# A change to a kernel

A Trainium2 kernel in Tile for eight cores. Each change is traced through the code before it is run; then its result is given, and at the end why.

## The inputs

From the reference program:

~~~python
kernel_name = 'mk_xattn_ffn_d1_seqx_r8_068f8f'
~~~

The reference program's inputs, by name, type and shape, before any split over the cores:

~~~text
x: bfloat16 [8, 128, 512]
ctx_4096: bfloat16 [8, 128, 512]
L0_xattn_Wq: bfloat16 [512, 4096]
L0_xattn_Wk: bfloat16 [512, 512]
L0_xattn_Wv: bfloat16 [512, 512]
L0_xattn_Wo: bfloat16 [4096, 512]
L0_ffn_w_gate: bfloat16 [1376, 512]
L0_ffn_w_up: bfloat16 [1376, 512]
L0_ffn_w_down: bfloat16 [512, 1376]
~~~

## The kernel

This version passes the check below. Parts that the changes do not touch are left out, as marked.

~~~python
from concourse import mybir
from concourse.masks import make_identity
F32 = mybir.dt.float32
BF16 = mybir.dt.bfloat16
U16 = mybir.dt.uint16
I16 = mybir.dt.int16
ALU = mybir.AluOpType
ACTF = mybir.ActivationFunctionType
AX = mybir.AxisListType
H = 512
I_ALL = 1376
IS = I_ALL // 8
NCH = 11
WGU = 4 * 2 * IS
WDC = NCH * 64
QMAX = 65535.0
MAGIC = 12582912.0
EPS = 1e-5
ATT_SCALE = 1.0 / (128.0 ** 0.5)
def input_shard_spec():
    ax = ("core_a", "core_b", "hbm")
    return {
        "x": (ax, None, None),
        "ctx_4096": (ax, None, None),
        "L0_ffn_w_gate": (ax, None),
        "L0_ffn_w_up": (ax, None),
        "L0_ffn_w_down": (ax, None),
    }
def kernel(tc, ins, outs):
    nc = tc.nc
    groups = [list(range(8))]
    out = outs[0]
    with (
        tc.sbuf_pool(name="const", bufs=1) as cst,
        tc.sbuf_pool(name="big", bufs=1) as big,
# ... lines 36 to 42 stand in the diff
        ct = big.tile([128, H], BF16, name="ct")
        wk = big.tile([128, 4, 512], BF16, name="wk")
        wv = big.tile([128, 4, 512], BF16, name="wv")
        wq = [big.tile([128, 4, 1024], BF16, name=f"wq{g}") for g in range(4)]
        wo = [big.tile([128, 8, 512], BF16, name=f"wo{g}") for g in range(4)]
        wgu_n = big.tile([128, 3, 512], BF16, name="wgu_n")
        wd_n = big.tile([128, 768], BF16, name="wd_n")
        nc.vector.memset(wgu_n[:, 2, :], 0.0)
        nc.vector.memset(wd_n[64:128, 608:768], 0.0)
        kview = ins["L0_xattn_Wk"][:, :].rearrange("(c p) n -> p c n", p=128)
        vview = ins["L0_xattn_Wv"][:, :].rearrange("(c p) n -> p c n", p=128)
        qview = ins["L0_xattn_Wq"][:, :].rearrange("(c p) n -> p c n", p=128)
        oview = ins["L0_xattn_Wo"][:, :].rearrange("(h p) n -> p h n", p=128)
        wg_d, wu_d, wd_d = ins["L0_ffn_w_gate"], ins["L0_ffn_w_up"], ins["L0_ffn_w_down"]
        nc.sync.dma_start(out=xt[:], in_=ins["x"][0])
        nc.scalar.dma_start(out=ct[:], in_=ins["ctx_4096"][0])
        nc.sync.dma_start(out=wk[:], in_=kview)
        nc.scalar.dma_start(out=wq[0][:, :, 0:512], in_=qview[:, :, 0:512])
        nc.sync.dma_start(out=wv[:], in_=vview)
        nc.scalar.dma_start(out=wq[0][:, :, 512:1024], in_=qview[:, :, 512:1024])
        nc.sync.dma_start(out=wgu_n[:, 0, :], in_=wg_d[0:128, :])
        nc.sync.dma_start(out=wgu_n[:, 1, :], in_=wu_d[0:128, :])
        nc.sync.dma_start(out=wgu_n[0:44, 2, :], in_=wg_d[128:IS, :])
        nc.sync.dma_start(out=wgu_n[64:108, 2, :], in_=wu_d[128:IS, :])
        nc.sync.dma_start(out=wd_n[0:64, :], in_=wd_d[:, 0:768])
        nc.sync.dma_start(out=wd_n[64:128, 0:608], in_=wd_d[:, 768:I_ALL])
        for g in range(3):
            nc.sync.dma_start(out=wq[g + 1][:], in_=qview[:, :, (g + 1) * 1024:(g + 2) * 1024])
            nc.sync.dma_start(out=wo[g][:], in_=oview[:, g * 8:g * 8 + 8, :])
# ... lines 72 to 93 stand in the diff
            rstd = cst.tile([128, 1], F32, name=f"rstd{tag}")
            nc.vector.bn_stats(st6[:], src)
            nc.vector.bn_aggr(mv[:], st6[:])
            ve = cst.tile([128, 1], F32, name=f"ve{tag}")
            nc.vector.tensor_scalar(ve[:], mv[:, 1:2], EPS, None, ALU.add)
            nc.gpsimd.tensor_tensor(rstd[:], ve[:], nhalf[:], ALU.pow)
# ... lines 100 to 110 stand in the diff
                tc.psum_pool(name="ptr", bufs=2) as ptr,
                tc.psum_pool(name="pmm", bufs=2) as pmm,
                tc.psum_pool(name="psc", bufs=3) as psc,
            ):
                hsT = big.tile([128, 4, 256], BF16, name="hsT")
                tps = ptr.tile([128, 8, 128], BF16, name="tps")
                for c in range(4):
                    nc.tensor.transpose(tps[:, c, :], ct[:, c * 128:(c + 1) * 128], identb[:])
                mv, rstd = ln_stats(xt[:], "a")
                nc.vector.tensor_copy(hsT[:, :, 0:128], tps[:, 0:4, :])
                xn = big.tile([128, H], BF16, name="xn")
                nc.vector.tensor_scalar(xn[:], xt[:], mv[:, 0:1], rstd[:], ALU.subtract, ALU.mult)
                tps = ptr.tile([128, 8, 128], BF16, name="tps")
                for c in range(4):
                    nc.tensor.transpose(tps[:, c, :], xn[:, c * 128:(c + 1) * 128], identb[:])
                nc.vector.tensor_copy(hsT[:, :, 128:256], tps[:, 0:4, :])
                kT = big.tile([128, 4, 256], BF16, name="kT")
                vt = big.tile([128, 2, 512], BF16, name="vt")
                for half in range(2):
                    ps = pmm.tile([128, 512], F32, name="mm")
                    for j in range(2):
                        kvh = half * 2 + j
                        for c in range(4):
                            nc.tensor.matmul(
                                ps[:, j * 256:(j + 1) * 256],
                                lhsT=wk[:, c, kvh * 128:(kvh + 1) * 128],
                                rhs=hsT[:, c, :], start=c == 0, stop=c == 3)
                    nc.scalar.copy(kT[:, half * 2:half * 2 + 2, :].rearrange("p a b -> p (a b)"), ps[:])
                def v_proj(t):
                    ps = pmm.tile([128, 512], F32, name="mm")
                    for c in range(4):
                        nc.tensor.matmul(ps[:], lhsT=hsT[:, c, t * 128:(t + 1) * 128],
                                         rhs=wv[:, c, :], start=c == 0, stop=c == 3)
                    nc.scalar.copy(vt[:, t, :], ps[:])
                acc = pacc.tile([128, 512], F32, name="acc")
                nc.tensor.matmul(acc[:], lhsT=identb[:], rhs=xt[:], start=True, stop=False)
                def q_proj(i):
                    qT = att.tile([128, 4, 128], BF16, name="qT", bufs=3)
                    g, b = divmod(i, 2)
                    ps = pmm.tile([128, 512], F32, name="mm")
                    for j in range(4):
                        hh = b * 4 + j
                        for c in range(4):
                            nc.tensor.matmul(
                                ps[:, j * 128:(j + 1) * 128],
                                lhsT=wq[g][:, c, hh * 128:(hh + 1) * 128],
                                rhs=hsT[:, c, 128:256], start=c == 0, stop=c == 3)
                    nc.scalar.activation(qT[:].rearrange("p a b -> p (a b)"), ps[:], ACTF.Copy, scale=ATT_SCALE)
                    return qT
                def scores(i, qT):
                    g = i // 2
                    P = att.tile([128, 4, 256], BF16, name="P", bufs=3)
                    nm = att.tile([128, 4], F32, name="nm", bufs=3)
                    rs = att.tile([128, 4], F32, name="rs", bufs=3)
                    ri = att.tile([128, 4], F32, name="ri", bufs=3)
                    Pn = att.tile([128, 4, 256], BF16, name="Pn", bufs=3)
                    sss = []
                    for b in range(2):
                        ss = psc.tile([128, 2, 256], F32, name="ss")
                        sss.append(ss)
                        for j in range(2):
                            nc.tensor.matmul(ss[:, j, :], lhsT=qT[:, b * 2 + j, :], rhs=kT[:, g, :],
                                             start=True, stop=True)
                        nc.vector.tensor_reduce(nm[:, b * 2:b * 2 + 2], ss[:], AX.X, ALU.max, negate=True)
                    for b in range(2):
                        for j in range(2):
                            h = b * 2 + j
                            nc.scalar.activation(P[:, h, :], sss[b][:, j, :], ACTF.Exp,
                                                 bias=nm[:, h:h + 1], accum_out=rs[:, h:h + 1])
                    def fin():
                        for b in range(2):
                            nc.vector.reciprocal(ri[:, b * 2:b * 2 + 2], rs[:, b * 2:b * 2 + 2])
                            for j in range(2):
                                h = b * 2 + j
                                nc.gpsimd.tensor_scalar(Pn[:, h, :], P[:, h, :], ri[:, h:h + 1], 1.0,
                                                        ALU.mult, ALU.mult)
                        return Pn
                    return fin
                def p_tr(Pn):
                    tps = ptr.tile([128, 8, 128], BF16, name="tps")
# ... lines 191 to 211 left out
                def quant_a(k, lo, w):
# ... lines 213 to 220 left out
                    q3 = qi[:].rearrange("p (n b) -> p n b", b=32)
                    f3 = wf[:].rearrange("p (n b) -> p n b", b=32)
                    nc.vector.tensor_reduce(am[:], s3, AX.X, ALU.max, apply_absolute_value=True)
                    nc.vector.tensor_scalar(sc[:], am[:], 1.0 / 7.0, 1e-12, ALU.mult, ALU.max)
                    nc.vector.reciprocal(iv[:], sc[:])
                    nc.vector.tensor_tensor(q3, s3, iv[:].unsqueeze(2).broadcast_to([128, nb, 32]), ALU.mult)
                    nc.vector.tensor_scalar(qi[:], qi[:], -8.0, 7.0, ALU.max, ALU.min)
                    nc.gpsimd.tensor_tensor(f3, q3, sc[:].unsqueeze(2).broadcast_to([128, nb, 32]), ALU.mult)
                    qw[k] = wf
                d4 = wsend[:, 0:WGU].rearrange("p (c f) -> p c f", c=4)
                d3 = wsend[:, WGU:].rearrange("p (c f) -> p c f", c=NCH)
                def quant_b(k):
                    wf = qw[k]
                    tps = ptr.tile([128, 8, 128], BF16, name="tps")
                    for c in range(4 if k < 3 else 6):
                        nc.tensor.transpose(tps[:, c, :], wf[:, c * 128:(c + 1) * 128], identb[:])
                    if k < 2:
                        nc.vector.tensor_copy(d4[:, :, k * IS:k * IS + 128], tps[:, 0:4, :])
                    elif k == 2:
                        nc.vector.tensor_copy(d4[:, :, 128:IS], tps[:, 0:4, 0:44])
                        nc.vector.tensor_copy(d4[:, :, IS + 128:2 * IS], tps[:, 0:4, 64:108])
                    else:
                        nc.vector.tensor_copy(d3[:, 0:6, :], tps[:, 0:6, 0:64])
                        nc.vector.tensor_copy(d3[:, 6:11, :], tps[:, 0:5, 64:128])
                qTs, fin, Pn, oT = {}, {}, {}, None
                qTs[0] = q_proj(0)
                v_proj(0)
                fin[0] = scores(0, qTs[0])
                v_proj(1)
                qTs[1] = q_proj(1)
                quant_a(0, 0, 512)
                fin[1] = scores(1, qTs[1])
                Pn[0] = fin[0]()
                quant_a(1, 512, 512)
                for i in range(8):
                    if i + 2 < 8:
                        qTs[i + 2] = q_proj(i + 2)
                    pT = p_tr(Pn[i])
                    if i + 1 < 8:
                        Pn[i + 1] = fin[i + 1]()
                    if oT is not None:
                        wo_mm(i - 1, oT)
                    if i + 2 < 8:
                        fin[i + 2] = scores(i + 2, qTs[i + 2])
                    oT = pv(i, pT)
                    if i < 2:
                        quant_a(i + 2, 1024 if i == 0 else 0, 512 if i == 0 else 768)
                    if i < 2:
                        quant_b(i)
                    if i in (2, 3):
                        quant_b(i)
                    if i == 3:
                        inc_g = cc.remote_dma_broadcast_einops(wall[:], wsend[:], remote_sem=sem_w,
                                                               repeat="R p f -> S p R f")
                wo_mm(7, oT)
                cc.wait_inc(sem_w, inc_g, acquire=[wall[:]])
                x1 = big.tile([128, H], F32, name="x1")
                mv, rstd = ln_stats(acc[:], "b")
                rm = cst.tile([128, 2], F32, name="rm")
                nc.vector.tensor_reduce(rm[:, 0:1], acc[:], AX.X, ALU.max)
                nc.vector.tensor_reduce(rm[:, 1:2], acc[:], AX.X, ALU.min, negate=True)
                st0 = cst.tile([128, 2], F32, name="st0")
                nc.vector.tensor_scalar(st0[:, 0:1], rm[:, 0:1], mv[:, 0:1], rstd[:], ALU.subtract, ALU.mult)
                nc.vector.tensor_scalar(st0[:, 1:2], rm[:, 1:2], mv[:, 0:1], rstd[:], ALU.add, ALU.mult)
                hn = big.tile([128, H], F32, name="hn")
                nc.vector.tensor_scalar(hn[:], acc[:], mv[:, 0:1], rstd[:], ALU.subtract, ALU.mult)
                nc.scalar.copy(x1[:], acc[:])
                wm = pmm.tile([128, 512], F32, name="mm")
                for _ in range(9):
                    nc.tensor.matmul(wm[:], lhsT=identb[:], rhs=wv[:, 0, :], start=True, stop=True)
            with (
                tc.sbuf_pool(name="ffn", bufs=1) as ffn,
                tc.psum_pool(name="pgu", bufs=1, reuse_waits="tile") as pgu,
            ):
                ub = [pgu.tile([128, 512], F32, name=f"ub{r}") for r in range(4)]
                gb = [pgu.tile([128, 512], F32, name=f"gb{r}") for r in range(4)]
                wscr = [3]
                def warm(n, w=512):
                    for _ in range(n):
                        nc.tensor.matmul(ub[wscr[0]][:, 0:w], lhsT=identb[:], rhs=wv[:, 0, 0:w], start=True, stop=True)
                CW = 2 * IS
                def small(n, tag):
                    return ffn.tile([128, n], F32, name=tag)
# ... lines 304 to 312 stand in the diff
                        k, n = self.k, self.n
                        loc = ffn.tile([n, 1], F32, name=f"loc{k}")
                        nc.vector.tensor_reduce(loc[:], self.pt, AX.X, ALU.max)
# ... lines 316 to 331 stand in the diff
                        zq = ffn.tile([128, 1], U16, name=f"zq{k}")
                        nc.vector.reciprocal(rec[:], self.pb[:, 0:1])
                        nc.vector.scalar_tensor_tensor(zq[:], rec[:], floor, self.pb[:, 1:2], ALU.min, ALU.mult)
                        if sign is None:
                            nc.vector.tensor_scalar(inv[:], rec[:], floor, None, ALU.min)
                        else:
                            nc.vector.tensor_scalar(inv[:], rec[:], floor, sign, ALU.min, ALU.mult)
                        nc.vector.tensor_copy(zp[:], zq[:])
                        if neg:
                            nzp = small(1, f"nzp{k}")
                            nc.vector.tensor_scalar(nzp[:], zq[:], -1.0, None, ALU.mult)
                            return inv, zp, nzp
                        return inv, zp
                e0 = Exch(0, 2)
                e0.transpose(st0[:])
                e0.send()
                warm(4)
                e0.gather()
                warm(3)
                inv0, zp0 = e0.params(1e12)
                hq = ffn.tile([128, H], U16, name="hq")
                hb = ffn.tile([128, H], BF16, name="hb")
                hT = ffn.tile([128, 4, 128], BF16, name="hT")
                for hf in range(2):
                    sl = slice(hf * 256, hf * 256 + 256)
                    nc.vector.tensor_scalar(hq[:, sl], hn[:, sl], inv0[:], zp0[:], ALU.mult, ALU.add)
                    nc.vector.tensor_scalar(hb[:, sl], hq[:, sl], zp0[:], None, ALU.subtract)
                    tb = ub[hf][:].bitcast(BF16)
                    for c in range(2):
                        nc.tensor.transpose(tb[:, c * 128:(c + 1) * 128],
                                            hb[:, hf * 256 + c * 128:hf * 256 + (c + 1) * 128], identb[:])
                    nc.scalar.copy(hT[:, 2 * hf:2 * hf + 2, :].rearrange("p a b -> p (a b)"), tb[:, 0:256])
                s0, hsh, F1 = small(1, "s0"), small(1, "hsh"), small(1, "F1")
# ... lines 365 to 497 stand in the diff
                ob = ffn.tile([128, NCH * 128], BF16, name="ob")
                nc.vector.memset(ob[:, I_ALL:], 0.0)
                e3.gather()
                warm(3)
                inv3, zp3 = e3.params(F3[:])
                s3 = small(1, "s3")
                oT2 = ffn.tile([128, NCH, 128], BF16, name="oT2")
                dn = [ub[0][:, 0:256], ub[1][:, 0:256]]
                def down(hf, c):
                    nc.tensor.matmul(dn[hf].rearrange("p (a b) -> p a b", a=4), lhsT=oT2[:, c, :],
                                     rhs=wall[:, 4 * hf:4 * hf + 4, WGU + c * 64:WGU + (c + 1) * 64],
                                     start=c == 0, stop=c == NCH - 1)
# ... lines 510 to 520 stand in the diff
                        nc.tensor.transpose(tb[:, (c - lo) * 128:(c - lo + 1) * 128],
                                            ob[:, c * 128:(c + 1) * 128], identb[:])
                    nc.scalar.copy(oT2[:, lo:hi, :].rearrange("p a b -> p (a b)"), tb[:, 0:(hi - lo) * 128])
# ... lines 524 to 532 stand in the diff
                    sl = slice(hf * 256, hf * 256 + 256)
                    nc.vector.scalar_tensor_tensor(osend[hf][:], dn[hf], s3[:], x1[:, sl], ALU.mult, ALU.add)
                    inc = cc.remote_dma_broadcast_einops(oall[hf][:], osend[hf][:], remote_sem=sem_o[hf],
                                                         repeat="R p f -> S p R f")
                    cc.wait_inc(sem_o[hf], inc, acquire=[oall[hf][:]])
        ov = out[:, :, :].rearrange("r p f -> p r f")
        nc.sync.dma_start(out=ov[:, :, 0:256], in_=oall[0][:])
        nc.scalar.dma_start(out=ov[:, :, 256:512], in_=oall[1][:])
~~~

## The check

Each version is built for the chip and then run in the instruction-level simulator with its race detector on. The run must end, and the outputs must be finite and agree with the reference within bounds. A version can fail by a data race, a semaphore race, a deadlock, NaN or inf, wrong values, a read of memory that it has not written, or a refusal by the build. The simulator fills memory that was never written with NaN and refuses most reads of bytes that still belong to an earlier tile. Tile gives a tile its slot at its first write; tiles of one tag take their slots in the order in which the code first writes them, while other ready work may be reordered; a deadlock over slots is found when the kernel is built. The race detector takes semaphore waits and drains, with what follows from them, as order. Queue order serves between TensorE's matmuls and transposes, except in the row-tile case below; on another engine it does not order a compute instruction's write after an earlier compute instruction's read, whatever the distance. It also counts as data races, when nothing orders them, two engines on one PSUM bank and 32-partition quadrant, reads included; two matmuls from different row tiles of one tiling mode into one bank and quadrant; and two Pool instructions in which different Q7 cores both read or both write the same 16 partitions, the cores being counted from each operand's start partition. A wait on an engine's compute instruction covers its earlier compute instructions. Most reads of SBUF or PSUM bytes last written under another tensor's name are refused, padding included.

## Change 1, to the kernel above

~~~diff
--- before.py
+++ after.py
@@ -36,7 +36,7 @@
     ):
         wsend = big.tile([128, WGU + WDC], BF16, name="wsend")
         wall = big.tile([128, 8, WGU + WDC], BF16, name="wall")
-        rx = [big.tile([n, 9, 1], F32, name=f"rx{i}") for i, n in enumerate((2, 2, 2, 1, 2))]
+        rx = [big.tile([n, 9, 1], F32, name=f"rx{i}") for i, n in enumerate((2, 2, 3, 2))]
         osend = [big.tile([128, H // 2], BF16, name=f"osend{i}") for i in range(2)]
         oall = [big.tile([128, 8, H // 2], BF16, name=f"oall{i}") for i in range(2)]
         xt = big.tile([128, H], BF16, name="xt")
@@ -72,22 +72,19 @@
         nc.sync.dma_start(out=wo[3][:], in_=oview[:, 24:32, :])
         identb = cst.tile([128, 128], BF16, name="identb")
         identf = cst.tile([128, 128], F32, name="identf")
-        ones = cst.tile([2, 128], F32, name="ones")
-        mask2 = cst.tile([2, 2], F32, name="mask2")
-        mask1 = cst.tile([1, 2], F32, name="mask1")
-        vec2 = cst.tile([1, 2], F32, name="vec2")
+        mask2 = cst.tile([2, 3], F32, name="mask2")
+        mask3 = cst.tile([3, 3], F32, name="mask3")
         nhalf = cst.tile([128, 1], F32, name="nhalf")
         make_identity(nc, identb[:])
         make_identity(nc, identf[:])
-        nc.vector.memset(ones[:], 1.0)
         nc.vector.memset(nhalf[:], -0.5)
         for r in rx:
             nc.vector.memset(r[:, 8, :], 0.0)
         nc.vector.memset(mask2[:, 0:1], 1.0 / QMAX)
-        nc.vector.memset(mask1[:, 0:1], 1.0 / QMAX)
-        nc.vector.memset(mask1[:, 1:2], 1.0)
-        nc.vector.memset(vec2[:], 0.0)
         nc.vector.tensor_copy(mask2[:, 1:2], identf[0:2, 1:2])
+        nc.vector.tensor_copy(mask2[:, 2:3], identf[0:2, 0:1])
+        nc.vector.tensor_scalar(mask3[:, 0:1], identf[0:3, 2:3], -1.0 / QMAX, 1.0 / QMAX, ALU.mult, ALU.add)
+        nc.vector.tensor_copy(mask3[:, 1:3], identf[0:3, 1:3])
         def ln_stats(src, tag):
             st6 = cst.tile([128, 6], F32, name=f"st6{tag}")
             mv = cst.tile([128, 2], F32, name=f"mv{tag}")
@@ -100,11 +97,11 @@
             return mv, rstd
         with tc.manual_schedule(), tc.collective(
             replica_groups=groups,
-            sems=8,
+            sems=7,
             shared_outs=[wall[:], *(r[:, 0:8, :] for r in rx), *(o[:] for o in oall)],
         ) as cc:
             sem_w, *sem_x = cc.sems
-            sem_o = sem_x[5:7]
+            sem_o = sem_x[4:6]
             with (
                 tc.sbuf_pool(name="att", bufs=2) as att,
                 tc.psum_pool(name="pacc", bufs=1) as pacc,
@@ -304,9 +301,9 @@
                 class Exch:
                     def __init__(self, k, n):
                         self.k, self.n = k, n
-                        i = (2, 0, 2, 0, 2)[k]
+                        i = (2, 0, 2, 0)[k]
                         self.pt = gb[i][0:n, 344:472]
-                        self.pb = gb[i + 1][:, 344 + 2 * k:346 + 2 * k]
+                        self.pb = gb[i + 1][:, 344 + 4 * k:347 + 4 * k]
                     def transpose(self, st):
                         nc.tensor.transpose(self.pt, st, identf[:])
                     def send(self):
@@ -316,16 +313,12 @@
                         inc = cc.remote_dma_broadcast_einops(rx[k][:, 0:8, :], loc[:], remote_sem=sem_x[k],
                                                              repeat="R p f -> S p R f")
                         cc.wait_inc(sem_x[k], inc, acquire=[rx[k][:, 0:8, :]])
-                    def gather(self, vec=None):
+                    def gather(self):
                         k, n = self.k, self.n
-                        self.gm = ffn.tile([n, 1], F32, name=f"gm{k}")
-                        nc.vector.tensor_reduce(self.gm[:], rx[k][:].rearrange("p a b -> p (a b)"), AX.X, ALU.max)
-                        self.dg = ffn.tile([n, 2], F32, name=f"dg{k}")
-                        if vec is None:
-                            nc.vector.tensor_scalar(self.dg[:], mask2[:], self.gm[:], None, ALU.mult)
-                        else:
-                            nc.vector.scalar_tensor_tensor(self.dg[:], mask1[:], self.gm[:], vec, ALU.mult, ALU.add)
-                        nc.tensor.matmul(self.pb, lhsT=ones[0:n, :], rhs=self.dg[:], start=True, stop=True)
+                        gm = ffn.tile([n, 1], F32, name=f"gm{k}")
+                        nc.vector.tensor_reduce(gm[:], rx[k][:].rearrange("p a b -> p (a b)"), AX.X, ALU.max)
+                        nc.tensor.matmul(self.pb, lhsT=gm[:].broadcast_to([n, 128]),
+                                         rhs=mask2[:] if n == 2 else mask3[:], start=True, stop=True)
                     def params(self, floor, sign=None, neg=False):
                         k = self.k
                         rec, inv, zp = small(1, f"rec{k}"), small(1, f"inv{k}"), small(1, f"zp{k}")
@@ -365,133 +358,141 @@
                 nc.vector.tensor_scalar(s0[:], e0.pb[:, 0:1], 1e-12, None, ALU.max)
                 nc.vector.tensor_scalar(hsh[:], s0[:], 0.5, None, ALU.mult)
                 nc.vector.tensor_scalar(F1[:], s0[:], 1e12, None, ALU.mult)
-                rg, ru = small(8, "rg"), small(8, "ru")
-                st1, stu = small(2, "st1"), small(2, "stu")
+                rg = small(8, "rg")
+                st1, stu, pn = small(2, "st1"), small(3, "stu"), small(3, "pn")
                 rgv = rg[:].rearrange("p (a b) -> p a b", a=2)
-                ruv = ru[:].rearrange("p (a b) -> p a b", a=2)
+                tr = ffn.tile([128, I_ALL], F32, name="tr")
+                t1 = ffn.tile([128, I_ALL], F32, name="t1")
+                junk = ffn.tile([128, CW], BF16, name="junk")
+                ue = ffn.tile([128, I_ALL], BF16, name="ue")
+                qg = ffn.tile([128, I_ALL], U16, name="qg")
+                qu = ffn.tile([128, I_ALL], U16, name="qu")
+                th = ffn.tile([128, I_ALL], F32, name="th")
+                sq = ffn.tile([128, I_ALL], U16, name="sq")
+                pp = ffn.tile([128, I_ALL], F32, name="pp")
+                uf = ffn.tile([128, I_ALL], F32, name="uf")
+                cs = [slice(j * CW, (j + 1) * CW) for j in range(4)]
                 def gu_mm(bank, j, up):
                     for c in range(4):
                         off = c * 2 * IS + up * IS
                         nc.tensor.matmul(bank[:, 0:CW].rearrange("p (a b) -> p a b", a=2), lhsT=hT[:, c, :],
                                          rhs=wall[:, 2 * j:2 * j + 2, off:off + IS], start=c == 0, stop=c == 3)
-                def mx(dst, bank, j):
-                    nc.vector.tensor_reduce(dst[:, 0, j:j + 1], bank[:, 0:CW], AX.X, ALU.max)
-                def mn(dst, bank, j):
-                    nc.vector.tensor_reduce(dst[:, 1, j:j + 1], bank[:, 0:CW], AX.X, ALU.min, negate=True)
+                def raw_sig(j):
+                    nc.scalar.activation(tr[:, cs[j]], gb[j][:, 0:CW], ACTF.Tanh, scale=hsh[:])
+                    nc.gpsimd.tensor_scalar(t1[:, cs[j]], tr[:, cs[j]], 1.0, 1.0, ALU.mult, ALU.add)
+                def u_copy(j):
+                    nc.scalar.copy(ue[:, cs[j]], ub[j][:, 0:CW])
+                def raw_min(j):
+                    nc.vector.tensor_tensor_reduce(junk[:], t1[:, cs[j]], gb[j][:, 0:CW], -1.0,
+                                                   0.0 if j == 0 else pn[:, j - 1:j], ALU.mult, ALU.max,
+                                                   pn[:, j:j + 1] if j < 3 else stu[:, 2:3])
+                def q_gate(j):
+                    nc.scalar.activation(qg[:, cs[j]], gb[j][:, 0:CW], ACTF.Identity, bias=zp1[:], scale=inv1[:])
+                def sig(j):
+                    nc.scalar.activation(th[:, cs[j]], qg[:, cs[j]], ACTF.Tanh, bias=hbias[:], scale=hs[:])
+                    nc.gpsimd.tensor_scalar(sq[:, cs[j]], th[:, cs[j]], 32768.0, 32768.0, ALU.mult, ALU.add)
+                def silu(j):
+                    nc.vector.scalar_tensor_tensor(pp[:, cs[j]], qg[:, cs[j]], zp1[:], sq[:, cs[j]],
+                                                   ALU.subtract, ALU.mult)
+                def u_fold(col, op):
+                    f1 = ffn.tile([128, 688], BF16, name=f"f1{col}")
+                    f2 = ffn.tile([128, 344], BF16, name=f"f2{col}")
+                    f3 = ffn.tile([128, 172], BF16, name=f"f3{col}")
+                    nc.vector.tensor_tensor(f1[:], ue[:, 0:688], ue[:, 688:1376], op)
+                    nc.vector.tensor_tensor(f2[:], f1[:, 0:344], f1[:, 344:688], op)
+                    nc.vector.tensor_tensor(f3[:], f2[:, 0:172], f2[:, 172:344], op)
+                    nc.vector.tensor_reduce(stu[:, col:col + 1], f3[:], AX.X, op, negate=col == 1)
                 for j in range(4):
                     gu_mm(gb[j], j, 0)
-                    mx(rgv, gb[j], j)
-                    mn(rgv, gb[j], j)
+                    nc.vector.tensor_reduce(rgv[:, 0, j:j + 1], gb[j][:, 0:CW], AX.X, ALU.max)
+                    nc.vector.tensor_reduce(rgv[:, 1, j:j + 1], gb[j][:, 0:CW], AX.X, ALU.min, negate=True)
+                    if j < 3:
+                        raw_sig(j)
                 nc.vector.tensor_reduce(st1[:], rgv, AX.X, ALU.max)
+                e1 = Exch(1, 2)
                 gu_mm(ub[0], 0, 1)
-                e1 = Exch(1, 2)
                 gu_mm(ub[1], 1, 1)
                 e1.transpose(st1[:])
                 gu_mm(ub[2], 2, 1)
                 gu_mm(ub[3], 3, 1)
+                u_copy(0)
+                u_copy(1)
+                raw_sig(3)
+                u_copy(2)
+                u_copy(3)
                 e1.send()
-                for j in range(2):
-                    mx(ruv, ub[j], j)
-                    mn(ruv, ub[j], j)
+                raw_min(0)
+                raw_min(1)
                 e1.gather()
-                mx(ruv, ub[2], 2)
+                raw_min(2)
                 inv1, zp1 = e1.params(F1[:])
-                hs, hbias = small(1, "hs"), small(1, "hbias")
+                hs, hbias, cp = small(1, "hs"), small(1, "hbias"), small(1, "cp")
                 nc.vector.tensor_scalar(hs[:], e1.pb[:, 0:1], hsh[:], 0.5e-12, ALU.mult, ALU.max)
                 nc.vector.tensor_scalar(hbias[:], zp1[:], hs[:], -1.0, ALU.mult, ALU.mult)
-                qg = ffn.tile([128, I_ALL], U16, name="qg")
-                qu = ffn.tile([128, I_ALL], U16, name="qu")
-                th = ffn.tile([128, I_ALL], F32, name="th")
-                sq = ffn.tile([128, I_ALL], U16, name="sq")
-                dd = ffn.tile([128, I_ALL], F32, name="dd")
-                pp = ffn.tile([128, I_ALL], F32, name="pp")
-                uf = ffn.tile([128, I_ALL], F32, name="uf")
-                cs = [slice(j * CW, (j + 1) * CW) for j in range(4)]
-                def q_act(dst, bank, j, inv, zp):
-                    nc.scalar.activation(dst[:, cs[j]], bank[:, 0:CW], ACTF.Identity, bias=zp[:], scale=inv[:])
-                def q_dve(dst, bank, j, inv, zp):
-                    nc.vector.tensor_scalar(dst[:, cs[j]], bank[:, 0:CW], inv[:], zp[:], ALU.mult, ALU.add)
-                q_dve(qg, gb[0], 0, inv1, zp1)
-                nzp1 = small(1, "nzp1")
-                nc.vector.tensor_scalar(nzp1[:], zp1[:], -1.0, None, ALU.mult)
-                q_act(qg, gb[1], 1, inv1, zp1)
-                q_act(qg, gb[2], 2, inv1, zp1)
-                q_dve(qg, gb[3], 3, inv1, zp1)
-                r2 = small(4, "r2")
-                st2 = small(1, "st2")
-                for j in (1, 0):
-                    nc.gpsimd.tensor_scalar(dd[:, cs[j]], qg[:, cs[j]], nzp1[:], 1.0, ALU.add, ALU.mult)
-                for j in range(4):
-                    nc.scalar.activation(th[:, cs[j]], qg[:, cs[j]], ACTF.Tanh, bias=hbias[:], scale=hs[:])
-                    nc.gpsimd.tensor_scalar(sq[:, cs[j]], th[:, cs[j]], 32768.0, 32768.0, ALU.mult, ALU.add)
-                def dd_dve(j):
-                    nc.vector.tensor_scalar(dd[:, cs[j]], qg[:, cs[j]], zp1[:], None, ALU.subtract)
-                def pp_dve(j, init, dst):
-                    nc.vector.tensor_tensor_reduce(pp[:, cs[j]], dd[:, cs[j]], sq[:, cs[j]], -1.0, init,
-                                                   ALU.mult, ALU.max, dst)
-                mn(ruv, ub[2], 2)
-                mx(ruv, ub[3], 3)
-                dd_dve(2)
-                pp_dve(0, 0.0, r2[:, 0:1])
-                mn(ruv, ub[3], 3)
-                nc.vector.tensor_reduce(stu[:], ruv, AX.X, ALU.max)
-                eu = Exch(2, 2)
+                qm = ffn.tile([128, 1], U16, name="qm")
+                tm = small(1, "tm")
+                sm = ffn.tile([128, 1], U16, name="sm")
+                pm, mxr = small(1, "pm"), small(1, "mxr")
+                nc.vector.tensor_scalar(qm[:], e1.pb[:, 2:3], inv1[:], zp1[:], ALU.mult, ALU.add)
+                q_gate(0)
+                q_gate(1)
+                sig(0)
+                sig(1)
+                nc.scalar.activation(tm[:], qm[:], ACTF.Tanh, bias=hbias[:], scale=hs[:])
+                q_gate(2)
+                sig(2)
+                q_gate(3)
+                sig(3)
+                raw_min(3)
+                u_fold(0, ALU.max)
+                u_fold(1, ALU.min)
+                eu = Exch(2, 3)
                 eu.transpose(stu[:])
-                pp_dve(1, 0.0, r2[:, 1:2])
-                dd_dve(3)
+                silu(0)
                 eu.send()
-                pp_dve(2, 0.0, r2[:, 2:3])
-                nc.vector.tensor_reduce(r2[:, 3:4], r2[:, 0:3], AX.X, ALU.max)
-                pp_dve(3, r2[:, 3:4], st2[:])
-                e2 = Exch(3, 1)
-                e2.transpose(st2[:])
-                e2.send()
-                qm = ffn.tile([1, 1], U16, name="qm")
-                tm = ffn.tile([1, 1], F32, name="tm")
-                sm = ffn.tile([1, 1], U16, name="sm")
-                pm = ffn.tile([1, 1], F32, name="pm")
-                nc.vector.tensor_scalar(qm[:], e1.gm[0:1, :], inv1[0:1, :], zp1[0:1, :], ALU.mult, ALU.add)
-                nc.scalar.activation(tm[:], qm[:], ACTF.Tanh, bias=hbias[0:1, :], scale=hs[0:1, :])
                 nc.vector.tensor_scalar(sm[:], tm[:], 32768.0, 32768.0, ALU.mult, ALU.add)
-                nc.vector.scalar_tensor_tensor(pm[:], qm[:], zp1[0:1, :], sm[:], ALU.subtract, ALU.mult)
-                nc.vector.tensor_scalar(vec2[:, 0:1], pm[:], 0.0, 1.0 / QMAX, ALU.max, ALU.mult)
-                cp, F2 = small(1, "cp"), small(1, "F2")
                 nc.vector.tensor_scalar(cp[:], hs[:], 2.0 / 65536.0, None, ALU.mult)
-                nc.vector.tensor_scalar(F2[:], cp[:], 1e12, None, ALU.mult)
+                nc.vector.scalar_tensor_tensor(pm[:], qm[:], zp1[:], sm[:], ALU.subtract, ALU.mult)
+                nc.vector.tensor_scalar(mxr[:], pm[:], 0.0, cp[:], ALU.max, ALU.mult)
+                silu(1)
                 eu.gather()
+                silu(2)
+                rr2, s2, rec2, inv2, zp2, nzp2 = (small(1, t) for t in ("rr2", "s2", "rec2", "inv2", "zp2", "nzp2"))
+                zq2 = ffn.tile([128, 1], U16, name="zq2")
+                nc.vector.tensor_scalar(rr2[:], eu.pb[:, 2:3], hsh[:], mxr[:], ALU.mult, ALU.add)
                 invu, zpu, nzpu = eu.params(F1[:], neg=True)
-                su = small(1, "su")
-                nc.vector.tensor_scalar(su[:], eu.pb[:, 0:1], s0[:], 1e-12, ALU.mult, ALU.max)
-                for j in range(4):
-                    q_act(qu, ub[j], j, invu, zpu)
-                    nc.gpsimd.tensor_scalar(uf[:, cs[j]], qu[:, cs[j]], nzpu[:], 1.0, ALU.add, ALU.mult)
-                e2.gather(vec2[:])
-                warm(10)
-                ninv2, zp2, nzp2 = e2.params(F2[:], -1.0, neg=True)
+                nc.vector.tensor_scalar(s2[:], rr2[:], 1.0 / QMAX, 1e-12, ALU.mult, ALU.max)
+                nmr = small(1, "nmr")
+                nc.vector.tensor_scalar(nmr[:], eu.pb[:, 2:3], hsh[:], None, ALU.mult)
+                nc.vector.reciprocal(rec2[:], s2[:])
+                nc.vector.tensor_scalar(qu[:], ue[:], invu[:], zpu[:], ALU.mult, ALU.add)
+                nc.vector.tensor_tensor(zq2[:], nmr[:], rec2[:], ALU.mult)
+                nc.vector.tensor_tensor(inv2[:], rec2[:], cp[:], ALU.mult)
+                nc.vector.tensor_copy(zp2[:], zq2[:])
+                nc.vector.tensor_scalar(nzp2[:], zq2[:], -1.0, None, ALU.mult)
+                silu(3)
+                su, co, F3 = small(1, "su"), small(1, "co"), small(1, "F3")
                 q2 = ffn.tile([128, I_ALL], U16, name="q2")
                 d2 = ffn.tile([128, I_ALL], F32, name="d2")
                 oo = ffn.tile([128, I_ALL], F32, name="oo")
-                nc.vector.tensor_scalar(q2[:, cs[0]], pp[:, cs[0]], ninv2[:], zp2[:], ALU.mult, ALU.add)
-                for j in range(1, 4):
-                    nc.scalar.activation(q2[:, cs[j]], pp[:, cs[j]], ACTF.Identity, bias=zp2[:], scale=ninv2[:])
-                    nc.gpsimd.tensor_scalar(d2[:, cs[j]], q2[:, cs[j]], nzp2[:], 1.0, ALU.add, ALU.mult)
                 r3 = small(8, "r3")
                 r3v = r3[:].rearrange("p (a b) -> p a b", a=2)
                 st3 = small(2, "st3")
-                nc.vector.scalar_tensor_tensor(oo[:, cs[0]], q2[:, cs[0]], zp2[:], uf[:, cs[0]], ALU.subtract, ALU.mult)
-                nc.vector.tensor_reduce(r3v[:, 0, 0:1], oo[:, cs[0]], AX.X, ALU.max)
                 for j in range(4):
-                    if j > 0:
-                        nc.vector.tensor_tensor_reduce(oo[:, cs[j]], d2[:, cs[j]], uf[:, cs[j]], 1.0, 0.0,
-                                                       ALU.mult, ALU.max, r3v[:, 0, j:j + 1])
+                    nc.scalar.activation(q2[:, cs[j]], pp[:, cs[j]], ACTF.Identity, bias=zp2[:], scale=inv2[:])
+                    nc.gpsimd.tensor_scalar(uf[:, cs[j]], qu[:, cs[j]], nzpu[:], 1.0, ALU.add, ALU.mult)
+                    nc.gpsimd.tensor_scalar(d2[:, cs[j]], q2[:, cs[j]], nzp2[:], 1.0, ALU.add, ALU.mult)
+                warm(10)
+                for j in range(4):
+                    nc.vector.tensor_tensor_reduce(oo[:, cs[j]], d2[:, cs[j]], uf[:, cs[j]], 1.0, 0.0,
+                                                   ALU.mult, ALU.max, r3v[:, 0, j:j + 1])
                     nc.vector.tensor_reduce(r3v[:, 1, j:j + 1], oo[:, cs[j]], AX.X, ALU.min, negate=True)
                 nc.vector.tensor_reduce(st3[:], r3v, AX.X, ALU.max)
-                e3 = Exch(4, 2)
+                e3 = Exch(3, 2)
                 e3.transpose(st3[:])
                 e3.send()
                 warm(4)
-                s2, co, F3 = small(1, "s2"), small(1, "co"), small(1, "F3")
-                nc.vector.tensor_scalar(s2[:], e2.pb[:, 0:1], cp[:], 1e-12, ALU.mult, ALU.max)
+                nc.vector.tensor_scalar(su[:], eu.pb[:, 0:1], s0[:], 1e-12, ALU.mult, ALU.max)
                 nc.vector.tensor_tensor(co[:], s2[:], su[:], ALU.mult)
                 nc.vector.tensor_scalar(F3[:], co[:], 1e12, None, ALU.mult)
                 q3 = ffn.tile([128, I_ALL], U16, name="q3")
@@ -510,11 +511,16 @@
                 chunks = [(0, 2), (2, 5), (5, 8), (8, 11)]
                 tbs = [ub[2], ub[3], gb[0], gb[1]]
                 nc.vector.tensor_scalar(q3[:, cs[0]], oo[:, cs[0]], inv3[:], zp3[:], ALU.mult, ALU.add)
-                nc.scalar.activation(q3[:, cs[3]], oo[:, cs[3]], ACTF.Identity, bias=zp3[:], scale=inv3[:])
-                nc.gpsimd.tensor_scalar(q3[:, cs[2]], oo[:, cs[2]], inv3[:], zp3[:], ALU.mult, ALU.add)
-                nc.vector.tensor_scalar(q3[:, cs[1]], oo[:, cs[1]], inv3[:], zp3[:], ALU.mult, ALU.add)
+                nc.gpsimd.tensor_scalar(q3[:, cs[1]], oo[:, cs[1]], inv3[:], zp3[:], ALU.mult, ALU.add)
+                nc.scalar.activation(q3[:, cs[2]], oo[:, cs[2]], ACTF.Identity, bias=zp3[:], scale=inv3[:])
+                def ob_dve(j):
+                    nc.vector.tensor_scalar(ob[:, cs[j]], q3[:, cs[j]], zp3[:], None, ALU.subtract)
+                ob_dve(0)
+                ob_dve(1)
+                nc.vector.tensor_scalar(q3[:, cs[3]], oo[:, cs[3]], inv3[:], zp3[:], ALU.mult, ALU.add)
+                ob_dve(2)
+                ob_dve(3)
                 for j in range(4):
-                    nc.vector.tensor_scalar(ob[:, cs[j]], q3[:, cs[j]], zp3[:], None, ALU.subtract)
                     lo, hi = chunks[j]
                     tb = tbs[j][:].bitcast(BF16)
                     for c in range(lo, hi):
@@ -524,9 +530,12 @@
                     if j > 0:
                         for c in range(*chunks[j - 1]):
                             down(0, c)
+                    if j > 1:
+                        for c in range(*chunks[j - 2]):
+                            down(1, c)
                 for c in range(8, 11):
                     down(0, c)
-                for c in range(NCH):
+                for c in range(5, 11):
                     down(1, c)
                 nc.vector.tensor_scalar(s3[:], e3.pb[:, 0:1], co[:], 1e-12, ALU.mult, ALU.max)
                 for hf in range(2):
~~~

### Trace

1. Hunks in order.
- `rx` goes from five tiles to four, with partitions 2, 2, 3, 2.
- `ones`, `mask1` and `vec2` go; `mask2` becomes [2,3] and `mask3` [3,3] is new.
- `sems` goes from 8 to 7, and `sem_o = sem_x[4:6]`.
- `Exch`: `pb` is three columns at 344+4k, and `gather` multiplies a broadcast `gm` by a mask.
- The gate/up middle is rewritten. New tiles are `tr`, `t1`, `junk`, `ue`, the fold tiles, and the small tiles `rr2`, `s2`, `rec2`, `inv2`, `zp2`, `nzp2`, `zq2`, `nmr`. `e2` is gone, `eu` is `Exch(2, 3)` and `e3` is `Exch(3, 2)`.
- Tail: `q3` is spread over other engines, `ob_dve` is split out, and `down(1, c)` is interleaved.

2. Semaphores and exchange count. `sem_w, *sem_x = cc.sems` with 7 leaves six in `sem_x`. Indices 0..3 serve k = 0..3, and 4:6 gives two for `sem_o`. Each `send` increments and waits on `sem_x[k]` once. The removed `e2` takes its send and its wait together, so no wait is orphaned.

3. Masks. Do the columns mean what `params` expects? `mask2` column 0 is 1/QMAX, column 1 picks row 1 (negated min) and column 2 picks row 0 (max). `mask3` column 0 is `identf[0:3,2:3] * (-1/QMAX) + 1/QMAX`: 1/QMAX, 1/QMAX, 0. Columns 1:3 pick rows 1 and 2. Every element is written before the first gather. `lhsT=gm[:].broadcast_to([n, 128])` is a K=n, M=128 fp32 stationary operand from SBUF with step 0; partitions come from dim 0. Output is [128,3] against rhs [n,3], so the shapes agree.

4. PSUM columns. `pb`: k=0 in gb[3] 344:347, k=1 in gb[1] 348:351, k=2 in gb[3] 352:355, k=3 in gb[1] 356:359. `pt`: gb[2], gb[0], gb[2], gb[0] at 344:472. The gate data lie in 0:344. Does a `start=True` matmul into gb[1] harm gate data still to be read by `q_gate(1)`? The Trainium skill's PSUM page says `first_mm` clears bits over the bank and not data, and no gate group is open by then, so the data survive. ScalarE and VectorE both read gb[j] (`raw_sig`, `raw_min`). They are accesses to one tile, and same-bank pairs on two engines are serialized by Tile.

5. Operands. `raw_min` takes SBUF `t1` and PSUM `gb[j]`, one PSUM tensor. GpSimd touches only `tr`, `t1`, `th`, `sq`, `qu`, `q2`, `q3`, `oo`, all SBUF. `junk` is bf16, while the accumulated value goes to fp32 `pn` or `stu`. First trip: init 0.0 into pn[0]. Middle: init pn[0] into pn[1], then init pn[1] into pn[2]. Last, j=3: init pn[2] into stu[2]. Each is written before it is read.

6. Algebra. `t1` = tanh(hsh·g)+1, so hsh·g·t1 is silu of the raw gate, and `eu.pb[:, 2:3]` times `hsh` is the negated minimum. `mxr` = max(pm,0)·cp with cp = hs·2/65536, matching `pp`·cp. `pp` now carries a plus sign, and `inv2 = rec2*cp` is positive. The minimum comes from unquantized values and `ue` is bf16; both are perturbations of a kind already present, since `hb` and `ob` are bf16. No gross value error appears.

7. Tail. `down(0)` covers 0:2, 2:5, 5:8, 8:11. `down(1)` covers 0:2 at j=2, 2:5 at j=3, then 5:11. Each chunk's `oT2` copy comes earlier in the text, and the two groups are in ub[0] and ub[1], separate banks. `q3` slices 0 to 3 are each written once before their `ob_dve`.

8. Tile names in pool `ffn`, which has `bufs=1`. `small(n, tag)` makes `ffn.tile([128, n], F32, name=tag)`, and tiles of one name share the tag's slots, as the repeated `tps` and `mm` do; here that is one slot. The new line creates `"rr2", "s2", "rec2", "inv2", "zp2", "nzp2"`, plus `name="zq2"`. `params` makes `f"rec{k}"`, `f"inv{k}"`, `f"zp{k}"`, `f"zq{k}"`, and with `neg=True` `f"nzp{k}"`. `eu = Exch(2, 3)` has k=2. So `rec2`, `inv2`, `zp2`, `zq2` and `nzp2` each name two tiles over one slot. Before the change the k=2 names came only from `params`: the silu exchange was k=3, and `ninv2` was only a Python variable.

9. Which of each pair writes first? The local tiles are created before `eu.params(F1[:], neg=True)` but first written after it. Slots go at first write, so `params` takes all five: `invu`, `zpu` and `nzpu` hold the slots of `inv2`, `zp2` and `nzp2`. Each local tile must then wait for the last accessor of the `params` tile.
- `rec2`: last read inside `params`; the later `reciprocal(rec2[:], s2[:])` gets the slot.
- `zq2`: last read by the `nzp` line inside `params`; free.
- `inv2` and `zp2`: last read by `tensor_scalar(qu[:], ue[:], invu[:], zpu[:], ...)`, which stands before both local writes; free.
- `nzp2`: `nzpu` is read by `nc.gpsimd.tensor_scalar(uf[:, cs[j]], qu[:, cs[j]], nzpu[:], 1.0, ...)` in the loop of four, which stands after `nc.vector.tensor_scalar(nzp2[:], zq2[:], -1.0, None, ALU.mult)`.

10. Does the last pair close or cycle? The local `nzp2` write needs the slot, so it must follow all four `uf` instructions. In the loop's order the Pool queue holds uf(0), d2(0), uf(1), d2(1), uf(2), d2(2), uf(3), d2(3). d2(0) reads the local `nzp2`. uf(1) stands behind d2(0) in Pool's FIFO. Hence: `nzp2` write waits for uf(3), uf(3) waits behind d2(0), d2(0) waits for the `nzp2` write. That is a cycle.

11. Can reordering break it? If all four `uf` were hoisted above d2(0) and above the `nzp2` write, the slot would come free, since `uf` needs only `qu` and `nzpu`. But this region is under `with tc.manual_schedule()`, which by its name keeps the written order. In that order the DVE instruction asks for a slot whose release depends on `uf` instructions that stand behind d2(0) on Pool, and d2(0) needs its result, so the `nzp2` write cannot be placed. The builder finds such a slot deadlock.

12. Weighing. Semaphores, masks, banks, operands, fold ranges and the `down` coverage hold. The fault is the single `nzp2` slot: `nzpu` is live across the first write of the local `nzp2`, with `d2` interleaved between the `uf` reads. It is met at build, ahead of any race or value question. The remaining doubt is whether the scheduler may hoist the `uf` reads. The forecast is a deadlock over the slot.

Verdict before the run: it deadlocks (chance of passing: 8 in 100).

### Result

The version deadlocked.

~~~text
concourse.bass_interp.DeadlockException: Deadlock detected!
Tile nzp2_1051 (needed by I-1072, InstTensorScalarPtr from kernel.py::472) is waiting for a slot of tag 'nzp2' (without tag= or offset=, a tile's tag is its name) of pool 'ffn' (bufs=1); all of that tag's slots are held by nzp2_1062.
If the tiles on a line above must be live at the same time, raise bufs= for their tag or give some of them another tag.
Core 0, ins I-1073, InstTensorScalarPtr from kernel.py::395 deadlocked waiting for instruction I-1072, InstTensorScalarPtr from kernel.py::472 to start in instruction I-1073
Core 0, ins I-1084, InstTensorScalarPtr from kernel.py::484 deadlocked waiting for instruction I-1072, InstTensorScalarPtr from kernel.py::472 to complete in instruction I-1084
Core 0, ins I-1086, InstTensorScalarPtr from kernel.py::483 deadlocked waiting for instruction I-1084, InstTensorScalarPtr from kernel.py::484 to start in instruction I-1086
Core 0, ins I-1087, InstTensorScalarPtr from kernel.py::484 deadlocked waiting for instruction I-1072, InstTensorScalarPtr from kernel.py::472 to complete in instruction I-1087
Core 0, ins I-1087, InstTensorScalarPtr from kernel.py::484 deadlocked waiting for instruction I-1086, InstTensorScalarPtr from kernel.py::483 to start in instruction I-1087
Core 0, ins I-1089, InstTensorScalarPtr from kernel.py::483 deadlocked waiting for instruction I-1087, InstTensorScalarPtr from kernel.py::484 to start in instruction I-1089
Core 0, ins I-1090, InstTensorScalarPtr from kernel.py::484 deadlocked waiting for instruction I-1089, InstTensorScalarPtr from kernel.py::483 to start in instruction I-1090
Core 0, ins I-1091, InstActivation from kernel.py::482 deadlocked waiting for instruction I-1073, InstTensorScalarPtr from kernel.py::395 to complete in instruction I-1091
Core 0, ins I-1092, InstTen
~~~

## Trying a fix

Steps 8 to 10 found it. Local `nzp2_1051`, needed by I-1072 at line 472, waits for the `bufs=1` slot held by `params`' `nzp2_1062`. I-1084 is d2(0), and I-1086, uf(1), queues behind it. All five shared names need separate tags; the cut message adds no other tile.

~~~diff
--- before.py
+++ after.py
@@ -458,6 +458,6 @@
                 eu.gather()
                 silu(2)
-                rr2, s2, rec2, inv2, zp2, nzp2 = (small(1, t) for t in ("rr2", "s2", "rec2", "inv2", "zp2", "nzp2"))
-                zq2 = ffn.tile([128, 1], U16, name="zq2")
+                rr2, s2, rec2, inv2, zp2, nzp2 = (small(1, t) for t in ("rr2", "s2", "recs", "invs", "zps", "nzps"))
+                zq2 = ffn.tile([128, 1], U16, name="zqs")
                 nc.vector.tensor_scalar(rr2[:], eu.pb[:, 2:3], hsh[:], mxr[:], ALU.mult, ALU.add)
                 invu, zpu, nzpu = eu.params(F1[:], neg=True)
~~~

With `recs`, `invs`, `zps`, `nzps` and `zqs` no local tile shares a slot with `params` at k=2, so I-1072 needs only its own operands and the cycle is gone. Five small tiles are added to a pool that is already well filled, so space is a small risk. The larger one is a fault that the deadlock hid: the step-0 fp32 stationary operand, the three-row exchange, or values shifted by the bf16 `ue`. Chance of passing: 80 in 100.

The patched version was refused by the build.

~~~text
(TensorTensor: I-312)Source Kernel "test_kernel:timed_kernel"File "kernel.py",line 225 [INTERNAL_ERROR] [NCC_IBIR766] Instruction I-312 (TensorTensor) cannot run on engine Pool: the Pool engine does not support a mixed int/float TensorTensor (in0=int16, in1=float32). This is an instruction-specific engine requirement. Please check if the opcode is allowed to run on this engine with this exact instruction configuration. - Please open a support ticket at https:/issues/new. You may also be able to obtain more information using the 'XLA_IR_DEBUG' and 'XLA_HLO_DEBUG' environment variables.
~~~

### A second try, on top of the first

The run shows that the first fault is gone: the message names no slot, and another fault that the deadlock had hidden now shows. The build refuses I-312 at line 225, a Pool TensorTensor with in0=int16 and in1=float32. Counting the shift of three lines, that is `nc.gpsimd.tensor_tensor(f3, q3, sc[:]...)` in `quant_a`: `q3` views `qi`, likely the int16 tile, and `sc` holds float32 scales. Change 1 does not touch the line; the printed text does not show why it was accepted before. One repair is to use an engine that takes mixed inputs. VectorE converts operands to fp32 and already writes `qi` just before, so moving the multiply there keeps its arithmetic. The only other printed Pool `tensor_tensor`, for `rstd`, has two F32 inputs and stays.

~~~diff
--- before.py
+++ after.py
@@ -223,5 +223,5 @@
                     nc.vector.tensor_tensor(q3, s3, iv[:].unsqueeze(2).broadcast_to([128, nb, 32]), ALU.mult)
                     nc.vector.tensor_scalar(qi[:], qi[:], -8.0, 7.0, ALU.max, ALU.min)
-                    nc.gpsimd.tensor_tensor(f3, q3, sc[:].unsqueeze(2).broadcast_to([128, nb, 32]), ALU.mult)
+                    nc.vector.tensor_tensor(f3, q3, sc[:].unsqueeze(2).broadcast_to([128, nb, 32]), ALU.mult)
                     qw[k] = wf
                 d4 = wsend[:, 0:WGU].rearrange("p (c f) -> p c f", c=4)
~~~

No printed Pool `tensor_tensor` mixes an integer with a float any more, and the multiply follows the VectorE writes of `qi` and `sc`, so Tile orders it without a new slot or tile. Both inputs start at partition 0. What remains is a further refusal by the build, perhaps of the broadcast stationary operand or of a new `tensor_tensor_reduce`, and wrong values in the rewritten exchange. That leaves a fair but not certain pass. Chance of passing: 77 in 100.

The patched version passed the check.

The run confirms that the first patch's tags and the move of `quant_a`'s multiply to VectorE together pass the check; the patched version was not run on a chip. Both changes cure their faults, and all of change 1 stays. The multiply gives up its place on Pool beside VectorE's work. "All five shared names need separate tags" is false: only `nzp2` did, as step 9 shows. "Five small tiles are added" is false too: the tiles were there already, and the patch only gives them five slots of their own. The int16 tile behind `q3` was a guess at left-out lines, and the message bears it out.

## Why change 1 failed

The deciding rule, one slot for a tag with `bufs=1`, is stated in the message; without `tag=` or `offset=`, a tile's tag is its name. The lifetimes come from the code. Before the change the silu exchange had k=3 and `ninv2` was only a Python variable, so the names that `params` builds for k=2 had no second tile.

The second fault has its own rule, which the build's refusal states: Pool does not support a TensorTensor whose inputs mix an integer and a float. The refused line in `quant_a` is older than change 1. The printed text does not show why it was not refused before. VectorE takes the mixed inputs, as the passing run shows.

On a chip. The build stops while the instructions are being ordered, so no program exists and nothing reaches a chip.

The trace in hindsight. The forecast was right, and steps 8 to 10 decided it.

Step 2, "Each `send` increments and waits", is false: `cc.wait_inc` by default only declares the count, and later accesses to `rx[k][:, 0:8, :]` wait for it. Step 5, "GpSimd touches only", is false: the new loops also write `uf` and `d2`, and read `nzpu` and the local `nzp2`, and the `q3` line reads `inv3` and `zp3`. All are SBUF, so its conclusion on memory stands. Step 1 lists `s2` among the new tiles, but the version before already made a tile of that name. The list also leaves out `pn` and `mxr`, which are new.

Step 11 rested on a guess, "by its name keeps the written order". The message settles that doubt: the second `uf` is held behind d2(0), so it was not hoisted above it.

The trace named no second fault. Step 5 checked the memory that GpSimd touches and not the input dtypes of its instructions. Step 12, "operands", counts them among the things that hold, while the build, once the deadlock was gone, refused the mixed Pool multiply in `quant_a`, a line outside the change.

To carry over. When a change renumbers helper objects that build tile names from an index, or adds tiles with literal names, list every resulting name in each pool. For each name with more tiles than its `bufs`, check that the last use of the tile that holds the slot can run before the first write of the tile that waits for it. A deadlock can hide a refusal by a later stage of the build, so check the input dtypes of each Pool `tensor_tensor` too, in lines that the change leaves alone as well.
